# A change to a kernel

A Trainium2 kernel in raw Bass. Each change is traced through the code before it is run; then its result is given, and at the end why.

## The inputs

From the reference program:

~~~python
kernel_name = 'mk_adaln_d2_jaxref_r4_3f2461'
~~~

The reference program's inputs, by name, type and shape:

~~~text
L0_attn_query: float32 [8, 512, 256]
L0_attn_W_Q: float32 [16, 256, 1]
L0_attn_W_K: float32 [16, 256, 1]
L0_attn_W_V: float32 [16, 256, 64]
L0_attn_W_O: float32 [256, 64, 16]
L0_ffn_router_w: float32 [256, 4]
L0_ffn_router_b: float32 [4]
L0_ffn_w1: float32 [4, 256, 1024]
L0_ffn_w3: float32 [4, 256, 1024]
L0_ffn_w2: float32 [4, 1024, 256]
L0_c: float32 [8, 256]
L0_wmod: float32 [256, 1536]
L1_attn_w_qkvw: float32 [256, 1024]
L1_attn_w_out: float32 [256, 256]
L1_ffn_Wr: float32 [256, 8]
L1_ffn_br: float32 [8]
L1_ffn_W1: float32 [8, 256, 1024]
L1_ffn_W2: float32 [8, 1024, 256]
L1_c: float32 [8, 256]
L1_wmod: float32 [256, 1536]
~~~

## The kernel

This version passes the check below. Parts that the changes do not touch are left out, as marked.

~~~python
import math
import concourse.bass as bass
from concourse import mybir
fp32 = mybir.dt.float32
i32 = mybir.dt.int32
f16 = mybir.dt.float16
ALU = mybir.AluOpType
ACT = mybir.ActivationFunctionType
AX = mybir.AxisListType
B, S, D = 8, 512, 256
T = B * S
NT = T // 128
# ... lines 13 to 16 left out
KONST = 16
SIGNALS = """konst silu cT_ps cT modc_ps modc modr_ps modr modg gr_ps gr bn rs_v rs_a xn xT_ps v_a v_d hi lo qk_ps
# ... lines 19 to 25 stand in the diff
        self.e, self.passed = e, {}
    def wait_ge(self, sem, n):
        if self.passed.get(sem, 0) < n:
            self.passed[sem] = n
            self.e.wait_ge(sem, n)
# ... lines 31 to 38 left out
def bc(ap, axis, n):
    a = ap.unsqueeze(axis)
    shape = list(a.shape)
    shape[axis] = n
    return a.broadcast_to(shape)
def shaped(v, shape):
    if len(shape) == 1:
        return v
    names = "abcdef"[:len(shape)]
    return v.rearrange(f"p ({' '.join(names)}) -> p {' '.join(names)}", **dict(zip(names[1:], shape[1:])))
def program(nc, x_in, wqk_in, wv_in, wo_in, rw_in, rb_in, w1_in, w3_in, w2_in, c0_in, m0_in,
# ... lines 50 to 52 left out
    with ctx:
# ... lines 54 to 64 left out
        st_ow, ld_oi = slots("st_ow", 8), slots("ld_oi", 4)
        X = sb("X", [128, NT, D])
        BIG = sb("BIG", [128, BIGW])
        BIG16 = BIG[:, :].bitcast(f16)
        ident = sb("ident", [128, 128])
# ... lines 70 to 84 left out
        ps = [ctx.enter_context(nc.psum_tensor(f"ps{i}", [128, 512], fp32)) for i in range(8)]
        def view(off, *shape, dt=None, parts=128):
            n = math.prod(shape)
            words = n // 2 if dt == f16 else n
            assert off + words <= BIGW, (off, shape)
            v = BIG[0:parts, off:off + words]
            return shaped(v.bitcast(dt) if dt is not None else v, shape)
        class Area:
            def __init__(self, start):
                self.at = start
            def __call__(self, *shape, dt=None, parts=128):
                v = view(self.at, *shape, dt=dt, parts=parts)
                n = math.prod(shape)
                self.at += (n + 1) // 2 if dt == f16 else n
                return v
            def ring(self, n, *shape, dt=None):
                return [self(*shape, dt=dt) for _ in range(n)]
            def pair(self, *shape):
                return self(*shape, dt=f16), self(*shape, dt=f16)
            def pairs(self, n, *shape):
                return [self.pair(*shape) for _ in range(n)]
# ... lines 106 to 111 left out
        area = Area(22912)
# ... lines 113 to 118 left out
        area = Area(0)
# ... lines 120 to 129 left out
        area = Area(lap)
# ... lines 131 to 154 left out
        class Moe:
            def __init__(self, l, E, CH, w_rt, b_rt, gated):
# ... lines 157 to 194 left out
                self.HTT = area.ring(2, 4, 128, dt=f16)
                self.UP = area.ring(2, 1024)
                self.UPT = area.pairs(1 if l else 2, 8, 128)
                self.YO = area.ring(2, D)
                if l == 0:
                    self.st, self.hv = area.ring(2, 1024), area.pairs(2, 1024)
                area = Area(base)
                self.YI = area.ring(3, CH, 4, D)
# ... lines 203 to 210 left out
        M = [Moe(0, 4, 2, rw_in, rb_in, True), Moe(1, 8, 1, wr_in, br_in, False)]
        CV = [len(m.slabs) for m in M]
        per_layer = {n: 0 for n in SIGNALS}
        for n, total in dict(sc_ps=8, hr=2 * NT, hs_hi=NT, hs_lo=NT, hT_ps=NT, hT=NT, lg_ps=NT, rw_hi=1, rw_lo=1,
# ... lines 215 to 217 left out
                             g_ps=8, cb_a=NT, cb_m=NT, cb_x=NT, cv_hi=CV[0], cv_lo=CV[0]).items():
# ... lines 219 to 223 left out
        for l in range(2):
            NS = M[l].NS
            slot_base[l] = dict(
                hi=[0, 0, 0] if l == 0 else [16 * len(range(k, M[0].NS, 3)) for k in range(3)],
                y=[0, 0] if l == 0 else [16 * len(range(k, M[0].NS, 2)) for k in range(2)],
                yi=[0, 0, 0] if l == 0 else [32 * len(range(k, 8, 3)) for k in range(3)],
                hb=0 if l == 0 else 128, r=0 if l == 0 else 32, ew=0 if l == 0 else 512,
# ... lines 231 to 258 stand in the diff
            h0, b = 4 * (n // 4), n % 4
            return h_.rearrange("p k (h b t) -> p k h b t", h=16, b=4)[:, :, h0:h0 + 4, b, :]
        def heads_next(q):
            c, q2 = q // 8, q % 8
# ... lines 263 to 275 stand in the diff
            xv = x_in.rearrange("(t p) d -> p t d", p=128)
            def load_x(i):
                e.dma_start(X[:, 8 * i:8 * i + 8, :], xv[:, 8 * i:8 * i + 8, :]).then_inc(ld_x[i], 16)
# ... lines 279 to 283 left out
            e.dma_start(shaped(wst[:, 0:64], (2, 32)), wqk_in.rearrange("(k p) n -> p k n", p=128)).then_inc(ld_w, 16)
            e.dma_start(shaped(wst[:, 64:2112], (2, 1024)), wv_in.rearrange("(k p) n -> p k n", p=128)).then_inc(ld_w, 16)
            e.dma_start(shaped(wst[:, 2112:4160], (8, 256)), wo_in.rearrange("(k p) n -> p k n", p=128)).then_inc(ld_w, 16)
# ... lines 287 to 289 left out
            def convert_load(l, c):
                x, n, src, k, hf = M[l].slabs[c]
                st = M[0].st if l else cv_st
                if c >= 2:
                    sp.wait_ge(s["cv_lo"], at(l, "cv_lo") + c - 1)
                e.dma_start(shaped(st[c % 2], (k // 2, 2048 // k)),
                            src[:, hf * k // 2:(hf + 1) * k // 2, :]).then_inc(ld_cv[c % 2], 16)
            def convert_store(l, c):
                x, n, src, k, hf = M[l].slabs[c]
                pr = (cv_pr if l == 0 else M[0].hv)[c % 2]
                nslab = M[l].nslab
                sp.wait_ge(s["cv_lo"], at(l, "cv_lo") + c + 1)
# ... lines 302 to 313 left out
            def weights_in(l, i):
                if l and i >= 20:
                    i = i + 1 if i < 31 else 20
                n = M[l].E * M[l].span // 32
                for k in range(2):
# ... lines 319 to 324 stand in the diff
                e.dma_start(m.RWf, m.w_rt.rearrange("(k p) n -> p k n", p=128)).then_inc(ld_r, 16)
                e.dma_start(m.RB, m.b_rt.unsqueeze(0).broadcast_to([128, m.E])).then_inc(ld_r, 16)
            def rows_out(l, i):
                sp.wait_ge(s["hs_lo"], at(l, "hs_lo") + i + 1)
# ... lines 329 to 333 left out
            def rows_back(l, g):
                m = M[l]
                if g == 0:
                    for k in range(2):
                        sp.wait_ge(st_y[k], slot_base[l]["y"][k] + 16 * len(range(k, m.NS, 2)))
                if g >= 3:
                    sp.wait_ge(s["cb_x"], (NT if l else 0) + ((4 * (g - 3) + 4) // 2 if l else 4 * (g - 3) + 4))
                    if l:
                        sp.wait_ge(s["cb_y"], (4 * (g - 3) + 4) // 2)
                for c in range(m.CH):
                    e.dma_start(m.YI[g % 3][:, c], m.YTv[:, c, 4 * g:4 * g + 4, :]).then_inc(ld_yi[g % 3], 16)
            sp.wait_ge(s["rs_v"], 32)
            sp.wait_ge(s["pr_ps"], NT)
# ... lines 347 to 353 left out
            sp.wait_ge(s["rt"], rt_at[0, "yi"])
            for k in range(4):
                sp.wait_ge(st_hb[k], 128)
# ... lines 357 to 361 left out
            sp.wait_ge(s["dn_ps"], M[0].NS)
            sp.wait_ge(s["ut_lo"], 2 * M[0].NS)
            e.dma_start(awq, qkvw_in.rearrange("(k p) n -> p k n", p=128)).then_inc(ld_aw, 16)
            e.dma_start(awu, wout_in.rearrange("(k p) n -> p k n", p=128)).then_inc(ld_aw, 16)
            for i in range(NT):
                if i % 4 == 3 and i // 4 + 3 < NT // 4:
# ... lines 368 to 378 stand in the diff
                if i >= 4:
                    sp.wait_ge(s["o_lo"], i - 3)
                e.dma_start(OI[i % 4], OWv[i]).then_inc(ld_oi[i % 4], 16)
            for c in range(7):
                heads_out(c)
# ... lines 384 to 392 stand in the diff
                weights_in(1, t)
            for t in range(NT + 6):
# ... lines 395 to 402 left out
            for i in range(NT):
                if i % 4 == 3:
                    sp.wait_ge(s["cb_x"], NT + (i + 1) // 2)
                    sp.wait_ge(s["cb_y"], (i + 1) // 2)
                    e.dma_start(ov[:, i - 3:i + 1, :], X[:, i - 3:i + 1, :]).then_inc(st_o, 16)
                    if i // 4 + 3 < NT // 4:
                        rows_back(1, i // 4 + 3)
            sp.wait_ge(st_o, 16 * NT // 4)
        def tensor(e):
            pe = Lane(e)
            def mm(o, lhsT, rhs, start, stop):
                return e.matmul(o, lhsT, rhs, start=start, stop=stop, skip_group_check=True)
            pe.wait_ge(s["konst"], 2)
            pe.wait_ge(s["silu"], 1)
            for l in range(2):
                for k in range(2):
                    last = e.transpose(pT[:, l, k, :], CS[:, l, k * 128:(k + 1) * 128], ident[0:8, 0:8])
# ... lines 420 to 483 left out
            def values(i):
                for hf in range(2):
                    u = ("v", i, hf)
                    vr_free(u)
                    pe.wait_ge(s["w_lo"], 2)
                    pe.wait_ge(s["lo"], i + 1)
                    for k in range(2):
                        for p, (a, w) in enumerate(HALVES):
                            m = mm(ps[4 + vr_no[u] % 2][:, :], (hTh, hTl)[a][:, k, i * 128:(i + 1) * 128],
                                   Wv[w][:, k, hf * 512:hf * 512 + 512], k == 0 and p == 0, k == 1 and p == 2)
                    m.then_inc(s["V_ps"], 1)
# ... lines 495 to 497 left out
            for j in range(2):
                pe.wait_ge(s["ck_lo"], j + 1)
                for m2 in range(2):
                    s4 = cks[:, m2, j].rearrange("p (b c) n -> p b c n", c=4)
# ... lines 502 to 693 left out
            def norm_tick(bh, t):
                for k, n in steps(16, N_DEPTH[bh], t):
                    what = N_STAGE[bh].get(k)
                    g = 16 * bh + n
                    if what == "project":
# ... lines 699 to 715 stand in the diff
                else:
                    pe.wait_ge(s["n_lop"], 4 * (h // 4) + 4)
                for k in range(2):
                    for p, (a, w) in enumerate(HALVES):
# ... lines 720 to 747 stand in the diff
                if i % 4 == 3 and i // 4 + 3 < 8:
                    gate_back(0, i // 4 + 3)
                if 16 <= i:
# ... lines 751 to 767 stand in the diff
                        n = i + i // 4 + 1
                        if i % 4 == 0:
                            qb_free(n - 1)
                            gate(1, 0, ps[(1, 3)[(n - 1) % 2]], i // 4).then_inc(s["gt_ps"], 1)
                        qb_free(n)
                        pe.wait_ge(s["aw_lo"], 2)
                        pe.wait_ge(s["oT"], i + 1)
                        for kk in range(2):
                            for p, (a, w) in enumerate(HALVES):
                                m = mm(ps[(1, 3)[n % 2]][:, 0:256], OIT[i % 2][:, 2 * a + kk, :], Wu[w][:, kk, :],
                                       kk == 0 and p == 0, kk == 1 and p == 2)
                        m.then_inc(s["pd_ps"], 1)
                    if k == 3:
                        pe.wait_ge(s["o_lo"], i + 1)
# ... lines 782 to 788 stand in the diff
                        m.then_inc(s["oT_ps"], 1)
# ... lines 790 to 805 stand in the diff
            for t in range(NT + 6):
                if 12 + t < NT + 7:
                    tail_tick(12 + t)
# ... lines 809 to 816 left out
        def vector(e):
            dve = Lane(e)
            def tt(o, a, b, op):
                return e.tensor_tensor(o, a, b, op)
            def stats(n, i):
# ... lines 822 to 824 left out
                e.bn_stats(bnst[:, r, :], X[:, i, :]).then_inc(s["bn"], 1)
                dve.wait_ge(s["bn"], 2 * n + 1)
                e.bn_aggr(stat[:, i, :], bnst[:, r, :]).then_inc(s["bn"], 1)
                if n % 4 == 3:
                    g = n // 4
                    dve.wait_ge(s["bn"], 2 * n + 2)
                    e.tensor_scalar(rstd[:, i - 3:i + 1], stat[:, i - 3:i + 1, 1], 1e-5, None, ALU.add).then_inc(s["rs_v"], 1)
                    dve.wait_ge(s["rs_a"], g + 1)
                    e.reciprocal(rstd[:, i - 3:i + 1], rstd[:, i - 3:i + 1]).then_inc(s["rs_v"], 1)
            def xnorm(dst, i):
                return e.tensor_scalar(dst, X[:, i, :], stat[:, i, 0:1], rstd[:, i:i + 1], ALU.subtract, ALU.mult)
# ... lines 836 to 840 left out
            def mod_columns(l):
# ... lines 842 to 844 left out
                e.tensor_scalar(modT[:, l, 2:4, :], modT[:, l, 2:4, :], 1.0, None, ALU.add).then_inc(s["modc"], 1)
# ... lines 846 to 966 left out
            def pre_tick(l, t):
                m_ = M[l]
                for k, i in steps(NT, 7, t):
# ... lines 970 to 980 left out
                    h, sc = m_.HR[i % 4], ps[4 + b % 2]
# ... lines 982 to 1129 left out
            def experts(l):
                m_ = M[l]
                NS = m_.NS
                def gated(j, hf):
                    if m_.gated:
# ... lines 1135 to 1138 left out
                        tt(us, us, ps[idx % 4][:, :], ALU.mult).then_inc(s["um"], 1)
                def up_lo(j):
                    ut = m_.UPT[j % len(m_.UPT)]
                    for q in range(2):
                        dve.wait_ge(s["ut_hi"], at(l, "ut_hi") + 2 * j + q + 1)
                        tt(ut[1][:, 4 * q:4 * q + 4, :], ps[6 + (2 + 3 * j + q) % 2][:, :].rearrange("p (j n) -> p j n", j=4),
                           ut[0][:, 4 * q:4 * q + 4, :], ALU.subtract).then_inc(s["ut_lo"], 1)
# ... lines 1146 to 1154 left out
            def combine(l, i):
# ... lines 1156 to 1159 left out
                if m_.CH == 2:
                    e.scalar_tensor_tensor(out=y, in0=y4[:, 1, i % 4, :], scalar=m_.GV[1][:, i:i + 1], in1=y,
                                           op0=ALU.mult, op1=ALU.add).then_inc(s["cb_s"], 1)
                    dve.wait_ge(s["cb_s"], i + 1)
                dve.wait_ge(s["g_ps"], at(l, "g_ps") + i // 4 + 1)
                tt(y, y, gk[:, 0:256], ALU.mult).then_inc(s["cb_m"], 1)
                if l and i % 2 == 0:
                    dve.wait_ge(s["cb_m"], NT + i + 1)
                    tt(X[:, i, :], X[:, i, :], y, ALU.add).then_inc(s["cb_y"], 1)
# ... lines 1169 to 1172 left out
            def norm_tick(bh, t):
                for k, n in steps(16, N_DEPTH[bh], t):
# ... lines 1175 to 1181 stand in the diff
                        i = norm_tile(bh, n)
                        ring = xnr[bh]
                        dve.wait_ge(s["rs_v"], 32 + 2 * (i // 4) + 2)
# ... lines 1185 to 1233 stand in the diff
                if i:
                    dve.wait_ge(s["cb_x"], i)
                    stats(2 * NT + i - 1, i - 1)
                if i >= 16:
                    norm_tick(0, i - 16)
            for t in range(17, 24):
# ... lines 1240 to 1260 stand in the diff
                        if i % 2:
                            dve.wait_ge(s["wx_d"], i // 2 + 1)
                        else:
                            dve.wait_ge(s["wx"], i // 2 + 1)
                        stats(3 * NT + i, i)
                    if k == 6:
                        n = i + i // 4 + 1
                        dve.wait_ge(s["pd_ps"], i + 1)
                        dve.wait_ge(s["gs"], i // 4 + 1)
                        if i >= 2:
                            if i % 2:
                                dve.wait_ge(s["wx_d"], i // 2)
                            else:
                                dve.wait_ge(s["wx"], i // 2)
                        tt(YG1[i % 2], ps[(1, 3)[n % 2]][:, 0:256], GS[i // 4 % 2], ALU.mult).then_inc(s["wy"], 1)
# ... lines 1276 to 1287 stand in the diff
                pre_tick(1, t)
            routing(1)
# ... lines 1290 to 1293 left out
        def scalar(e):
            act = Lane(e)
            def copy(o, i):
                return e.activation(o, i, ACT.Copy)
# ... lines 1298 to 1304 left out
            def weight_hi(n):
                pair, a, b = weights0[n]
                act.wait_ge(ld_w, 48)
                copy(pair[0].rearrange(FLAT), wst[:, a:b]).then_inc(s["w_hi"], 1)
            for t in range(A_TICKS):
# ... lines 1310 to 1313 left out
                for k, n in steps(NT, 9, t):
                    if k == 4:
# ... lines 1316 to 1319 left out
                        copy(hTh[:, :, n * 128:(n + 1) * 128], vr0[n % 5]).then_inc(s["hi"], 1)
# ... lines 1321 to 1451 left out
            def combine(l, i):
# ... lines 1453 to 1456 left out
                e.activation(y, y, ACT.Copy, scale=m_.GV[0][:, i:i + 1]).then_inc(s["cb_a"], 1)
# ... lines 1458 to 1461 left out
            def norm_tick(bh, t):
                for k, n in steps(16, N_DEPTH[bh], t):
                    what = N_STAGE[bh].get(k)
                    g = 16 * bh + n
                    ring = vr1[bh]
                    v = ring[n % len(ring)]
                    if what == "project":
                        project(0, n)
                    if what == "fourth":
                        act.wait_ge(s["n_v"], 2 * g + 2)
                        if bh:
                            act.wait_ge(s["pj_ps"], 48 + 4 * (n // 4) + 4)
                        copy(place1(HFh, n), v.rearrange("p k (h t) -> p k h t", h=4)).then_inc(s["n_hi"], 1)
                    if what == "third":
                        b = norm_tile(bh, n) // 4
                        act.wait_ge(s["n_xT"], g + 1)
                        act.wait_ge(s["modc"], 4)
                        if n >= len(ring):
                            if bh:
                                act.wait_ge(s["n_lod"], n + 1 - len(ring))
# ... lines 1482 to 1505 stand in the diff
            for i in range(NT + 1):
                if i < NT:
# ... lines 1508 to 1510 left out
                if i >= 16:
                    norm_tick(0, i - 16)
            for t in range(17, 24):
# ... lines 1514 to 1529 stand in the diff
                        root(24 + i // 4, i)
                    if k == 5 and i % 4 == 0:
                        b = i // 4
                        act.wait_ge(s["gt_ps"], b + 1)
                        if b >= 2:
                            act.wait_ge(s["wy"], 4 * (b - 2) + 4)
                        copy(GS[b % 2], ps[(1, 3)[(i + b) % 2]][:, 0:256]).then_inc(s["gs"], 1)
                    if k == 4:
                        act.wait_ge(s["oT_ps"], i + 1)
                        if i >= 2:
                            act.wait_ge(s["pd_ps"], i - 1)
                        copy(OIT[i % 2], bank16(2)).then_inc(s["oT"], 1)
                    if k == 2:
                        act.wait_ge(ld_oi[i % 4], 16 * (i // 4 + 1))
                        if i >= 2:
                            act.wait_ge(s["oT_ps"], i - 1)
# ... lines 1546 to 1552 stand in the diff
                pre_tick(1, t)
            routing(1)
# ... lines 1555 to 1557 left out
        def gpsimd(e):
# ... lines 1559 to 1564 left out
            def tt(o, a, b, op):
                return e.tensor_tensor(o, a, b, op)
            e.memset(ident[:, :], 0.0).then_inc(k, 1)
            pool.wait_ge(k, 1)
            affine(ident[:, :], ALU.not_equal, 1.0, 0, [[-1, 128]], 1).then_inc(k, 1)
# ... lines 1570 to 1580 left out
            e.tensor_copy(ident16[:, :], ident[:, :]).then_inc(k, 1)
# ... lines 1582 to 1584 left out
            for t in range(A_TICKS):
                for st, n in steps(NT, 9, t):
                    if st == 6:
                        pool.wait_ge(s["hi"], n + 1)
                        cut = slice(n * 128, (n + 1) * 128)
                        tt(hTl[:, :, cut], vr0[n % 5], hTh[:, :, cut], ALU.subtract).then_inc(s["lo"], 1)
# ... lines 1591 to 1615 left out
            def routing(l):
# ... lines 1617 to 1622 left out
                for c in range(m_.CH):
                    for g in range(4):
# ... lines 1625 to 1627 left out
                        tt(a1[:, :, 0, :], a1[:, :, 0, :], bc(tile_no[:, c, 8 * g:8 * g + 8], 2, NS), ALU.mult).then_inc(s["a1_p"], 1)
# ... lines 1629 to 1652 left out
            def combine(l, i):
                y = M[l].YI[i // 4 % 3][:, 0, i % 4, :]
                if l == 0 or i % 2:
                    pool.wait_ge(s["cb_m"], at(l, "cb_m") + i + 1)
                    tt(X[:, i, :], X[:, i, :], y, ALU.add).then_inc(s["cb_x"], 1)
# ... lines 1658 to 1662 left out
            def norm_tick(t):
                for st, n in steps(16, N_DEPTH[0], t):
                    if N_STAGE[0].get(st) == "fifth":
                        pool.wait_ge(s["n_hi"], n + 1)
                        tt(place1(HFl, n), vr1[0][n % 3].rearrange("p k (h t) -> p k h t", h=4), place1(HFh, n), ALU.subtract).then_inc(s["n_lop"], 1)
            def products(q):
# ... lines 1669 to 1685 stand in the diff
                if i >= 16:
# ... lines 1687 to 1702 stand in the diff
                        pool.wait_ge(s["wy"], i + 1)
                        tt(X[:, i, :], X[:, i, :], YG1[i % 2], ALU.add).then_inc(s["wx"], 1)
                    if st == 2:
                        pool.wait_ge(s["o_hi"], i + 1)
# ... lines 1707 to 1713 stand in the diff
                pre_tick(1, t)
            routing(1)
# ... lines 1716 to 1724 left out
def lay_out(i, np):
    a = {k: np.ascontiguousarray(v) for k, v in i.items()}
    return {
        "x": a["L0_attn_query"].reshape(T, D),
        "wqk": np.ascontiguousarray(np.concatenate([a["L0_attn_W_Q"][:, :, 0], a["L0_attn_W_K"][:, :, 0]]).T),
        "wv": np.ascontiguousarray(a["L0_attn_W_V"].transpose(1, 0, 2).reshape(D, 1024)),
        "wo": np.ascontiguousarray(a["L0_attn_W_O"].transpose(2, 1, 0).reshape(1024, D)),
# ... lines 1732 to 1738 left out
def kernel(**inputs):
# ... lines 1740 to 1745 left out
    out = nc.dram_tensor("out_0", (T, D), fp32, kind="ExternalOutput").ap()
# ... lines 1747 to 1749 left out
~~~

## The check

Each version is built for the chip and then run in the instruction-level simulator with its race detector on. The run must end, and the outputs must be finite and agree with the reference within bounds. A version can fail by a data race, a semaphore race, a deadlock, NaN or inf, wrong values, a read of memory that it has not written, or a refusal by the build. The simulator fills memory that was never written with NaN and refuses most reads of bytes that still belong to an earlier tile. The race detector takes semaphore waits and drains, with what follows from them, as order. Queue order serves between TensorE's matmuls and transposes, except in the row-tile case below; on another engine it does not order a compute instruction's write after an earlier compute instruction's read, whatever the distance. It also counts as data races, when nothing orders them, two engines on one PSUM bank and 32-partition quadrant, reads included; two matmuls from different row tiles of one tiling mode into one bank and quadrant; and two Pool instructions in which different Q7 cores both read or both write the same 16 partitions, the cores being counted from each operand's start partition. A wait on an engine's compute instruction covers its earlier compute instructions. Most reads of SBUF or PSUM bytes last written under another tensor's name are refused, padding included.

## Change 1, to the kernel above

~~~diff
--- before.py
+++ after.py
@@ -19,7 +19,7 @@
 w_hi w_lo th ck_hi ck_lo kc_ps dn V_ps kvf kv_hi kv_lo cum cum_b rd hd hdT_ps ht_hi ht_lo pr_ps yg cv_hi cv_lo
 sc_ps hr hs_hi hs_lo hT_ps hT lg_ps rw_hi rw_lo rt rt_a rt_p rt_ps it a1_p mp_ps
 tn_ps hTc up_ps su um uT_ps ut_hi ut_lo dn_ps y g_ps cb_a cb_s cb_m cb_x cb_y
-aw_hi aw_lo n_xn n_xT n_v n_hi n_lop n_lod pj_ps qk pm pm_d s_ps sm df et vm vm_p vr tot_ps fin
+aw_hi aw_lo n_xn n_xT n_v n_hi n_lop n_lod pj_ps qk rl_ps qt seld pm pm_d s_ps sm mx_ps e_ps e_sb vm vm_p vr rcp fin
 o_hi o_lo oT_ps oT gt_ps gs pd_ps wy wx wx_d""".split()
 class Lane:
     def __init__(self, e):
@@ -231,28 +231,35 @@
                 cv=0 if l == 0 else 16 * (CV[0] // 2), sv=0 if l == 0 else 32 * (CV[0] // 2))
         area = Area(0)
         HFh, HFl = area.pair(2, 2048)
-        QK = area.ring(2, 16, 256)
-        PB = area.ring(3, 2, 16, 64)
+        KQ = area(16, 128)
+        VW = area.ring(3, 16, 128)
+        PB = area.ring(3, 4, 2, 256)
         Wq, Wu = area.pair(2, 1024), area.pair(2, 256)
+        YG1 = [view(area.at + 256 * n, D) for n in range(2)]
         xnr, vr1 = area.ring(3, D), area.ring(3, 2, 128)
         SM = area.ring(4, 2, 16)
-        RS = area(16, 16)
-        awq = PB[0].rearrange('p q k f -> p (q k f)').rearrange('p (a b) -> p a b', a=2)
-        awu = PB[1].rearrange('p q k f -> p (q k f)')[:, 0:512].rearrange('p (a b) -> p a b', a=2)
+        negid, seld = area(128), area(32)
+        awq = PB[0].rearrange('p b r f -> p (b r f)').rearrange('p (a b) -> p a b', a=2)
+        awu = PB[1].rearrange('p b r f -> p (b r f)')[:, 0:512].rearrange('p (a b) -> p a b', a=2)
         assert area.at <= 4 * 3 * 2048
-        PV = area(2, 1024)
-        ET = area.ring(2, 16, 16, 16)
-        DF = area.ring(2, 2, 16, 16)
-        OB = area.ring(2, 16, 64)
+        PV = area.ring(2, 2, 16, 5, 16)
+        OB = area.ring(2, 16, 16, 5)
+        QT = area.ring(2, 4, 2, 16, 16)
+        OF = [area(16, 64), view(35968, 16, 64)]
+        assert area.at <= 35968
+        area = Area(36992)
         xnr = [xnr, xnr + [view(area.at + 256 * n, D) for n in range(4)]]
-        vr1 = [vr1, vr1 + [view(area.at + 256 * n, 2, 128) for n in range(4, 11)]]
+        vr1 = [vr1, vr1 + [view(area.at + 256 * n, 2, 128) for n in range(4, 10)]]
         OI, OIP, OIT = area.ring(4, D), area.ring(2, 2, D, dt=f16), area.ring(2, 4, 128, dt=f16)
-        YG1, GS = area.ring(2, D), area.ring(2, D)
+        GS = area.ring(2, D)
+        EB = (5, 7)
         OW = dram("OW", [T * 4, 64])
         OWv = OW.rearrange("(t p r) f -> t p (r f)", p=128, r=4)
         N_DEPTH = (9, 10)
         N_STAGE = ({0: "first", 1: "second", 2: "third", 3: "fourth", 4: "fifth", 8: "project"},
                    {0: "first", 2: "second", 4: "third", 5: "fourth", 9: "fifth"})
+        def n_bank(g):
+            return 6 if g >= 16 else 6 + g % 2
         def norm_tile(bh, n):
             return 16 * bh + 4 * (n % 4) + n // 4
         def place1(h_, n):
@@ -263,13 +270,17 @@
             if c == 7:
                 return range(0)
             if c == 3:
-                return range(4 * (q2 - 2), 4 * (q2 - 2) + 4) if 2 <= q2 < 6 else range(0)
-            return range(3 * (q2 - 1), 3 * (q2 - 1) + 3 + (q2 == 5)) if 1 <= q2 < 6 else range(0)
+                return {3: range(0, 4), 4: range(4, 10), 5: range(10, 16)}.get(q2, range(0))
+            return range(3 * q2, min(3 * q2 + 3, 16)) if q2 < 6 else range(0)
         NQ = 64
         def pm_by(q):
-            return ("d", "d") if q == 0 else ("d", "p") if q == 1 else ("p", "p")
+            return ("d", "p") if q < 2 else ("p", "p")
         pm_p = [sum(pm_by(r).count("p") for r in range(q + 1)) for q in range(NQ)]
         pm_v = [sum(pm_by(r).count("d") for r in range(q + 1)) for q in range(NQ)]
+        def vm_cut(q):
+            return 8 if q < 61 else 0
+        vm_n = [sum(2 if vm_cut(r) else 1 for r in range(q + 1)) for q in range(NQ)]
+        N_FIRST, N_LAST = 20, 27
         ov = out.rearrange("(t p) d -> p t d", p=128)
         def sync(e):
             sp = Lane(e)
@@ -319,6 +330,8 @@
                     sp.wait_ge(st_cv[k], slot_base[l]["sv"] + 32 * (CV[l] // 2))
                 if l and i == 20:
                     sp.wait_ge(s["pd_ps"], NT)
+                    sp.wait_ge(s["wx"], NT // 2)
+                    sp.wait_ge(s["wx_d"], NT // 2)
                 e.dma_start(BIG16[:, i * n:(i + 1) * n], WD[l][:, i * n:(i + 1) * n]).then_inc(ld_ew, 16)
             def router_in(l):
                 m = M[l]
@@ -368,11 +381,11 @@
                     rows_back(0, i // 4 + 3)
             def heads_out(c):
                 bh, ci = c // 4, c % 4
-                sp.wait_ge(s["fin"], 3 * c + 3)
+                sp.wait_ge(s["fin"], 2 * c + 2)
                 for b in range(4):
                     r0 = (ci * 8 + bh * 4 + b) * 512
                     e.dma_start(OW[r0:r0 + 512, :].rearrange("(h t) f -> t h f", t=32),
-                                OB[c % 2][32 * b:32 * b + 32, :, :]).then_inc(st_ow[c], 16)
+                                OF[c % 2][32 * b:32 * b + 32, :, :]).then_inc(st_ow[c], 16)
             def out_in(i):
                 c = 4 * ((i % 8) // 4) + i // 8
                 sp.wait_ge(st_ow[c], 64)
@@ -384,9 +397,9 @@
             for t in range(6):
                 out_in(t)
             heads_out(7)
-            sp.wait_ge(s["fin"], 24)
-            sp.wait_ge(s["tot_ps"], 8)
-            sp.wait_ge(s["et"], 64)
+            sp.wait_ge(s["fin"], 16)
+            sp.wait_ge(s["vr"], NQ)
+            sp.wait_ge(s["mx_ps"], NQ)
             router_in(1)
             for t in range(6):
                 out_in(6 + t)
@@ -699,17 +712,25 @@
                         project(0, n)
                     if what == "second":
                         pe.wait_ge(s["n_xn"], g + 1)
-                        if g >= 2:
+                        if bh:
+                            pe.wait_ge(s["n_v"], 2 * g)
+                        elif g >= 2:
                             pe.wait_ge(s["n_v"], 2 * g - 2)
                         for kk in range(2):
                             xn = xnr[bh][n % len(xnr[bh])]
-                            m = e.transpose(ps[6 + g % 2][:, kk * 128:(kk + 1) * 128], xn[:, kk * 128:(kk + 1) * 128], ident[:, :])
+                            m = e.transpose(ps[n_bank(g)][:, kk * 128:(kk + 1) * 128], xn[:, kk * 128:(kk + 1) * 128], ident[:, :])
                         m.then_inc(s["n_xT"], 1)
+            def pj_free(n):
+                if n >= 2:
+                    c, h = (n - 2) // 20, (n - 2) % 20
+                    if h < 16:
+                        pe.wait_ge(s["qk"], 2 * (16 * c + h) + 2)
+                    else:
+                        pe.wait_ge(s["qt"], 4 * c + h - 15)
             def project(c, h):
-                n = 16 * c + h
                 bh, ci = c // 4, c % 4
-                if n >= 2:
-                    pe.wait_ge(s["qk"], n - 1)
+                n = 20 * c + h
+                pj_free(n)
                 pe.wait_ge(s["aw_lo"], 1)
                 if bh:
                     pe.wait_ge(s["n_lod"], 4 * (h // 4) + 4)
@@ -720,28 +741,35 @@
                         m = mm(ps[n % 2][:, 0:256], (HFh, HFl)[a][:, k, 128 * h:128 * h + 128], Wq[w][:, k, 256 * ci:256 * ci + 256],
                                k == 0 and p == 0, k == 1 and p == 2)
                 m.then_inc(s["pj_ps"], 1)
+            def turn_qk(c):
+                pe.wait_ge(s["qk"], 32 * c + 32)
+                src = KQ.rearrange("p h (s f d) -> p d s h f", s=2, d=4)
+                for b in range(4):
+                    n = 20 * c + 16 + b
+                    pj_free(n)
+                    for d in range(4):
+                        m = mm(shaped(ps[n % 2][32 * d:32 * d + 32, :], (2, 16, 16)), ident[32 * b:32 * b + 32, 32 * b:32 * b + 32],
+                               src[32 * b:32 * b + 32, d], True, True)
+                    m.then_inc(s["rl_ps"], 1)
             def scores(q):
                 if q >= NQ:
                     return
                 if pm_by(q).count("d"):
                     pe.wait_ge(s["pm_d"], pm_v[q])
-                if pm_by(q).count("p"):
-                    pe.wait_ge(s["pm"], pm_p[q])
+                pe.wait_ge(s["pm"], pm_p[q])
                 if q >= 3:
-                    pe.wait_ge(s["df"], q - 2)
+                    pe.wait_ge(s["e_sb"], q - 2)
                 else:
                     pe.wait_ge(s["cb_m"], NT)
-                pv = PB[q % 3].rearrange("p q k (f d) -> p (q k f) d", d=4)
-                for d in range(4):
-                    m = mm(ps[2 + q % 3][:, :], ident[:, :], pv[:, :, d], d == 0, d == 3)
+                    pe.wait_ge(s["seld"], 4)
+                for b in range(4):
+                    m = mm(ps[2 + q % 3][32 * b:32 * b + 32, :], seld, PB[q % 3][:, b].rearrange("p r f -> p (r f)"), True, False)
                 m.then_inc(s["s_ps"], 1)
-            def totals(c):
-                pe.wait_ge(s["et"], 8 * c + 8)
-                if c:
-                    pe.wait_ge(s["fin"], 3 * c - 2)
-                for k in range(16):
-                    m = mm(ps[5][:, 0:256], ident[:, :], ET[c % 2][:, k].rearrange("p q f -> p (q f)"), k == 0, k == 15)
-                m.then_inc(s["tot_ps"], 1)
+            def less_max(q):
+                if q >= NQ:
+                    return
+                pe.wait_ge(s["sm"], q + 1)
+                mm(shaped(ps[2 + q % 3][:, :], (2, 16, 16)), negid, bc(SM[q % 4], 2, 16), False, True).then_inc(s["mx_ps"], 1)
             for g in range(3):
                 gate_back(0, g)
             for i in range(NT + 1):
@@ -751,17 +779,20 @@
                     norm_tick(0, i - 16)
             for t in range(17, 24):
                 norm_tick(0, t)
+            turn_qk(0)
             scores(0)
             scores(1)
+            less_max(0)
             for q in range(NQ):
+                less_max(q + 1)
                 scores(q + 2)
                 for h in heads_next(q):
                     project(q // 8 + 1, h)
-                if 22 <= q < 32:
+                if N_FIRST <= q < N_LAST:
                     for n in range(4):
-                        norm_tick(1, 4 * (q - 22) + n)
-                if q % 8 == 7:
-                    totals(q // 8)
+                        norm_tick(1, 4 * (q - N_FIRST) + n)
+                if q % 8 == 5 and q < 56:
+                    turn_qk(q // 8 + 1)
             def tail_tick(t):
                 for k, i in steps(NT, 8, t):
                     if k == 5:
@@ -782,7 +813,7 @@
                         if i:
                             pe.wait_ge(s["oT"], i)
                         else:
-                            pe.wait_ge(s["df"], NQ)
+                            pe.wait_ge(s["e_sb"], NQ)
                         flat = OIP[i % 2].rearrange(FLAT)
                         for kk in range(4):
                             m = e.transpose(bank16(2)[:, kk, :], flat[:, kk * 128:(kk + 1) * 128], ident16[:, :])
@@ -790,16 +821,17 @@
             def qb_free(n):
                 n -= 2
                 if n < 0:
-                    pe.wait_ge(s["df"], NQ)
-                    pe.wait_ge(s["qk"], 128)
+                    pe.wait_ge(s["e_sb"], NQ)
+                    pe.wait_ge(s["qk"], 256)
+                    pe.wait_ge(s["qt"], 32)
                 elif n % 5 == 0:
                     pe.wait_ge(s["gs"], n // 5 + 1)
                 else:
                     pe.wait_ge(s["wy"], n - n // 5)
             for t in range(6):
                 tail_tick(t)
-            pe.wait_ge(s["et"], NQ)
-            pe.wait_ge(s["fin"], 24)
+            pe.wait_ge(s["vr"], NQ)
+            pe.wait_ge(s["fin"], 16)
             scale_rows(1, 0)
             for t in range(6, 12):
                 tail_tick(t)
@@ -1175,7 +1207,7 @@
                     what = N_STAGE[bh].get(k)
                     g = 16 * bh + n
                     if what == "fifth" and bh:
-                        v, r = vr1[1][n % 10], n
+                        v = vr1[1][n % len(vr1[1])]
                         dve.wait_ge(s["n_hi"], g + 1)
                         tt(place1(HFl, n), v.rearrange("p k (h t) -> p k h t", h=4), place1(HFh, n), ALU.subtract).then_inc(s["n_lod"], 1)
                     if what == "first":
@@ -1185,49 +1217,42 @@
                         if n >= len(ring):
                             dve.wait_ge(s["n_xT"], g + 1 - len(ring))
                         xnorm(ring[n % len(ring)], i).then_inc(s["n_xn"], 1)
-            def products(q, half):
-                c, q2 = q // 8, q % 8
-                dve.wait_ge(s["qk"], 16 * c + 16)
+            def products(q, r):
+                dve.wait_ge(s["qt"], 4)
                 dve.wait_ge(s["aw_lo"], 2)
-                qk = QK[c % 2]
-                tt(PB[q % 3][:, half], bc(qk[:, 2 * q2 + half, 0:64], 1, 16), qk[:, :, 64:128], ALU.mult).then_inc(s["pm_d"], 1)
-            def soft(q):
+                tt(PB[q][:, :, r].rearrange("p b (k f) -> p b k f", k=16),
+                   bc(QT[0][:, :, 0, 2 * q + r, :], 2, 16), QT[0][:, :, 1], ALU.mult).then_inc(s["pm_d"], 1)
+            def top(q):
                 if q >= NQ:
                     return
-                s4 = ps[2 + q % 3][:, :].rearrange("p (q k f) -> p q k f", q=2, k=16)
                 dve.wait_ge(s["s_ps"], q + 1)
                 if q >= 4:
-                    dve.wait_ge(s["df"], q - 3)
-                e.tensor_reduce(SM[q % 4], s4.rearrange("p q k f -> p q f k"), AX.X, ALU.max).then_inc(s["sm"], 1)
-                dve.wait_ge(s["sm"], q + 1)
+                    dve.wait_ge(s["mx_ps"], q - 3)
+                e.tensor_reduce(SM[q % 4], shaped(ps[2 + q % 3][:, :], (2, 16, 16)).rearrange("p r k f -> p r f k"),
+                                AX.X, ALU.max).then_inc(s["sm"], 1)
+            def values(q, r):
+                n = 16 if r == 0 else vm_cut(q)
+                if not n:
+                    return
+                dve.wait_ge(s["e_ps"], q + 1)
                 if q >= 2:
-                    dve.wait_ge(s["et"], q - 1)
-                tt(DF[q % 2], s4, bc(SM[q % 4], 2, 16), ALU.subtract).then_inc(s["df"], 1)
-            def values(q):
+                    dve.wait_ge(s["vr"], q - 1)
+                et = shaped(ps[EB[q % 2]][:, :], (2, 16, 16))[:, r].rearrange("p k f -> p f k")
+                v = VW[q // 8 % 3][:, :, 0:64].rearrange("p k (f d) -> p f d k", d=4)
+                tt(PV[q % 2][:, r, 0:n, 0:4, :], bc(et[:, 0:n], 2, 4), v[:, 0:n], ALU.mult).then_inc(s["vm"], 1)
+            def sums(q):
+                if q < 0:
+                    return
                 c, q2 = q // 8, q % 8
-                et, qk, ob = ET[c % 2], QK[c % 2], OB[c % 2]
-                dve.wait_ge(s["et"], q + 1)
-                if q:
-                    dve.wait_ge(s["vr"], q)
-                for r in range(2 if q < 61 else 1):
-                    tt(PV[:, r].rearrange("p (f d k) -> p f d k", f=16, d=4), bc(et[:, :, 2 * q2 + r, :].rearrange("p k f -> p f k"), 2, 4),
-                       qk[:, :, 128:192].rearrange("p k (f d) -> p f d k", d=4), ALU.mult).then_inc(s["vm"], 1)
-                dve.wait_ge(s["vm"], 2 * q + 2 if q < 61 else 122 + (q - 60))
-                if q >= 61:
-                    dve.wait_ge(s["vm_p"], q - 60)
+                dve.wait_ge(s["vm"], vm_n[q])
+                dve.wait_ge(s["vm_p"], q + 1)
+                dve.wait_ge(s["e_sb"], q + 1)
                 if q2 == 0 and c >= 2:
-                    dve.wait_ge(st_ow[c - 2], 64)
-                e.tensor_reduce(ob[:, 2 * q2:2 * q2 + 2, :], PV.rearrange("p q (n k) -> p (q n) k", k=16), AX.X, ALU.add).then_inc(s["vr"], 1)
-            def finish(c):
-                ob, qk = OB[c % 2], QK[c % 2]
-                dve.wait_ge(s["tot_ps"], c + 1)
-                e.reciprocal(RS.rearrange("p q f -> p (q f)"), ps[5][:, 0:256]).then_inc(s["fin"], 1)
-                dve.wait_ge(s["fin"], 3 * c + 1)
-                dve.wait_ge(s["vr"], 8 * c + 8)
-                o4 = ob.rearrange("p q (f d) -> p q f d", d=4)
-                tt(o4, o4, bc(RS, 3, 4), ALU.mult).then_inc(s["fin"], 1)
-                dve.wait_ge(s["fin"], 3 * c + 2)
-                tt(ob, ob, qk[:, :, 192:256], ALU.mult).then_inc(s["fin"], 1)
+                    dve.wait_ge(s["fin"], 2 * (c - 2) + 1)
+                e.tensor_reduce(OB[c % 2][:, 2 * q2:2 * q2 + 2], PV[q % 2], AX.X, ALU.add).then_inc(s["vr"], 1)
+                if q2 == 7:
+                    dve.wait_ge(s["vr"], q + 1)
+                    e.reciprocal(OB[c % 2][:, :, :, 4], OB[c % 2][:, :, :, 4]).then_inc(s["rcp"], 1)
             for i in range(NT + 1):
                 if i < NT:
                     combine(0, i)
@@ -1240,21 +1265,24 @@
                 norm_tick(0, t)
             dve.wait_ge(s["cb_x"], NT)
             products(0, 0)
-            products(0, 1)
             products(1, 0)
-            soft(0)
+            top(0)
             for q in range(NQ):
-                if 22 <= q < 32:
-                    norm_tick(1, 4 * (q - 22))
-                soft(q + 1)
-                if 22 <= q < 32:
-                    norm_tick(1, 4 * (q - 22) + 1)
-                    norm_tick(1, 4 * (q - 22) + 2)
-                values(q)
-                if 22 <= q < 32:
-                    norm_tick(1, 4 * (q - 22) + 3)
-                if q % 8 == 0 and q:
-                    finish(q // 8 - 1)
+                busy = N_FIRST <= q < N_LAST
+                t = 4 * (q - N_FIRST)
+                if busy:
+                    norm_tick(1, t)
+                top(q + 1)
+                if busy:
+                    norm_tick(1, t + 1)
+                values(q, 0)
+                if busy:
+                    norm_tick(1, t + 2)
+                values(q, 1)
+                if busy:
+                    norm_tick(1, t + 3)
+                sums(q - 1)
+            sums(NQ - 1)
             def tail_tick(t):
                 for k, i in steps(NT, 8, t):
                     if k == 7:
@@ -1276,12 +1304,9 @@
                         if i % 2:
                             dve.wait_ge(s["wy"], i + 1)
                             tt(X[:, i, :], X[:, i, :], YG1[i % 2], ALU.add).then_inc(s["wx_d"], 1)
-            for t in range(6):
+            for t in range(12):
                 tail_tick(t)
-            finish(7)
-            for t in range(6, 12):
-                tail_tick(t)
-            dve.wait_ge(s["et"], NQ)
+            dve.wait_ge(s["fin"], 16)
             for t in range(NT + 6):
                 if 12 + t < NT + 7:
                     tail_tick(12 + t)
@@ -1482,24 +1507,34 @@
                             else:
                                 act.wait_ge(s["n_lop"], n + 1 - len(ring))
                         for kk in range(2):
-                            e.activation(v[:, kk, :], ps[6 + g % 2][:, kk * 128:(kk + 1) * 128], ACT.Identity,
+                            e.activation(v[:, kk, :], ps[n_bank(g)][:, kk * 128:(kk + 1) * 128], ACT.Identity,
                                          bias=modT[:, 1, kk, b:b + 1], scale=modT[:, 1, 2 + kk, b:b + 1]).then_inc(s["n_v"], 1)
             def project(c, h):
-                n = 16 * c + h
-                act.wait_ge(s["pj_ps"], n + 1)
-                if c >= 2:
-                    act.wait_ge(s["fin"], 3 * (c - 2) + 3)
-                copy(QK[c % 2][:, h, :], ps[n % 2][:, 0:256]).then_inc(s["qk"], 1)
-            def soft(q):
+                n = 20 * c + h
+                act.wait_ge(s["pj_ps"], 16 * c + h + 1)
+                if c:
+                    act.wait_ge(s["rl_ps"], 4 * c)
+                if c >= 3:
+                    act.wait_ge(s["fin"], 2 * (c - 3) + 2)
+                copy(KQ[:, h, :], ps[n % 2][:, 0:128]).then_inc(s["qk"], 1)
+                copy(VW[c % 3][:, h, :], ps[n % 2][:, 128:256]).then_inc(s["qk"], 1)
+            def turn_qk(c):
+                for b in range(4):
+                    act.wait_ge(s["rl_ps"], 4 * c + b + 1)
+                    if c >= 2:
+                        act.wait_ge(s["pm"], pm_p[8 * (c - 2) + 7])
+                    copy(QT[c % 2][:, b].rearrange("p s h f -> p (s h f)"), ps[(20 * c + 16 + b) % 2][:, :]).then_inc(s["qt"], 1)
+            def powers(q):
                 if q >= NQ:
                     return
-                c, q2 = q // 8, q % 8
-                act.wait_ge(s["df"], q + 1)
-                if q2 == 0 and c >= 2:
-                    act.wait_ge(s["tot_ps"], c - 1)
-                    act.wait_ge(s["vr"], 8 * (c - 2) + 8)
-                e.activation(ET[c % 2][:, :, 2 * q2:2 * q2 + 2, :].rearrange("p k q f -> p q k f"), DF[q % 2],
-                             ACT.Exp, scale=0.5).then_inc(s["et"], 1)
+                act.wait_ge(s["mx_ps"], q + 1)
+                if q >= 2:
+                    act.wait_ge(s["vm"], vm_n[q - 2])
+                    act.wait_ge(s["vr"], q - 1)
+                sc = ps[2 + q % 3][:, :]
+                e.activation(ps[EB[q % 2]][:, :], sc, ACT.Exp, scale=0.5).then_inc(s["e_ps"], 1)
+                e.activation(PV[q % 2][:, :, :, 4, :].rearrange("p r f k -> p r k f"), shaped(sc, (2, 16, 16)),
+                             ACT.Exp, scale=0.5).then_inc(s["e_sb"], 1)
             act.wait_ge(ld_aw, 32)
             copy(Wq[0].rearrange(FLAT), awq.rearrange(FLAT)).then_inc(s["aw_hi"], 1)
             copy(Wu[0].rearrange(FLAT), awu.rearrange(FLAT)).then_inc(s["aw_hi"], 1)
@@ -1514,16 +1549,17 @@
                 norm_tick(0, t)
             act.wait_ge(s["cb_x"], NT)
             act.wait_ge(s["cb_m"], NT)
-            soft(0)
+            turn_qk(0)
+            powers(0)
             for q in range(NQ):
+                powers(q + 1)
                 for h in heads_next(q):
                     project(q // 8 + 1, h)
-                if 22 <= q < 32:
-                    norm_tick(1, 4 * (q - 22))
-                soft(q + 1)
-                if 22 <= q < 32:
-                    for n in range(1, 4):
-                        norm_tick(1, 4 * (q - 22) + n)
+                if N_FIRST <= q < N_LAST:
+                    for n in range(4):
+                        norm_tick(1, 4 * (q - N_FIRST) + n)
+                if q % 8 == 5 and q < 56:
+                    turn_qk(q // 8 + 1)
             def tail_tick(t):
                 for k, i in steps(NT, 8, t):
                     if k == 7 and i % 4 == 3:
@@ -1546,7 +1582,7 @@
                         copy(OIP[i % 2][:, 0, :], OI[i % 4]).then_inc(s["o_hi"], 1)
             for t in range(12):
                 tail_tick(t)
-            act.wait_ge(s["fin"], 24)
+            act.wait_ge(s["fin"], 16)
             for t in range(NT + 6):
                 if 12 + t < NT + 7:
                     tail_tick(12 + t)
@@ -1669,17 +1705,40 @@
                 if q >= NQ:
                     return
                 c, q2 = q // 8, q % 8
-                qk = QK[c % 2]
+                qt = QT[c % 2]
                 for r in range(2):
                     if pm_by(q)[r] == "p":
-                        pool.wait_ge(s["qk"], 16 * c + 16)
+                        pool.wait_ge(s["qt"], 4 * c + 4)
                         if q >= 3:
                             pool.wait_ge(s["s_ps"], q - 2)
-                        tt(PB[q % 3][:, r], bc(qk[:, 2 * q2 + r, 0:64], 1, 16), qk[:, :, 64:128], ALU.mult).then_inc(s["pm"], 1)
+                        tt(PB[q % 3][:, :, r].rearrange("p b (k f) -> p b k f", k=16), bc(qt[:, :, 0, 2 * q2 + r, :], 2, 16),
+                           qt[:, :, 1], ALU.mult).then_inc(s["pm"], 1)
+            def values(q):
+                n = vm_cut(q)
+                pool.wait_ge(s["e_sb"], q + 1)
+                if q >= 2:
+                    pool.wait_ge(s["vr"], q - 1)
+                v = VW[q // 8 % 3][:, :, 0:64].rearrange("p k (f d) -> p f d k", d=4)
+                tt(PV[q % 2][:, 1, n:16, 0:4, :], bc(PV[q % 2][:, 1, n:16, 4, :], 2, 4), v[:, n:16], ALU.mult).then_inc(s["vm_p"], 1)
+            def finish(c, what):
+                o = OF[c % 2].rearrange("p q (f d) -> p q f d", d=4)
+                if what == "divide":
+                    pool.wait_ge(s["rcp"], c + 1)
+                    if c >= 2:
+                        pool.wait_ge(st_ow[c - 2], 64)
+                    tt(o, OB[c % 2][:, :, :, 0:4], bc(OB[c % 2][:, :, :, 4], 3, 4), ALU.mult).then_inc(s["fin"], 1)
+                else:
+                    pool.wait_ge(s["fin"], 2 * c + 1)
+                    tt(OF[c % 2], OF[c % 2], VW[c % 3][:, :, 64:128], ALU.mult).then_inc(s["fin"], 1)
             pool.wait_ge(s["aw_hi"], 1)
             tt(Wq[1].rearrange(FLAT), awq.rearrange(FLAT), Wq[0].rearrange(FLAT), ALU.subtract).then_inc(s["aw_lo"], 1)
             pool.wait_ge(s["aw_hi"], 2)
             tt(Wu[1].rearrange(FLAT), awu.rearrange(FLAT), Wu[0].rearrange(FLAT), ALU.subtract).then_inc(s["aw_lo"], 1)
+            e.tensor_scalar(negid, ident[:, :], -1.0, None, ALU.mult).then_inc(s["seld"], 1)
+            tt(seld, ident[:, 0:32], ident[:, 32:64], ALU.add).then_inc(s["seld"], 1)
+            for d in (2, 3):
+                pool.wait_ge(s["seld"], d)
+                tt(seld, seld, ident[:, 32 * d:32 * d + 32], ALU.add).then_inc(s["seld"], 1)
             for i in range(NT + 1):
                 if i < NT:
                     combine(0, i)
@@ -1687,16 +1746,18 @@
                     norm_tick(i - 16)
             for t in range(17, 24):
                 norm_tick(t)
+            pool.wait_ge(s["cb_x"], NT)
+            products(0)
             products(1)
             for q in range(NQ):
                 products(q + 2)
-                if q >= 61:
-                    c, q2 = q // 8, q % 8
-                    pool.wait_ge(s["et"], q + 1)
-                    pool.wait_ge(s["vr"], q)
-                    tt(PV[:, 1].rearrange("p (f d k) -> p f d k", f=16, d=4),
-                       bc(ET[c % 2][:, :, 2 * q2 + 1, :].rearrange("p k f -> p f k"), 2, 4),
-                       QK[c % 2][:, :, 128:192].rearrange("p k (f d) -> p f d k", d=4), ALU.mult).then_inc(s["vm_p"], 1)
+                values(q)
+                if q % 8 == 1 and q > 8:
+                    finish(q // 8 - 1, "divide")
+                if q % 8 == 2 and q > 8:
+                    finish(q // 8 - 1, "weigh")
+            finish(7, "divide")
+            finish(7, "weigh")
             def tail_tick(t):
                 for st, i in steps(NT, 8, t):
                     if st == 6 and i % 2 == 0:
@@ -1707,7 +1768,7 @@
                         tt(OIP[i % 2][:, 1, :], OI[i % 4], OIP[i % 2][:, 0, :], ALU.subtract).then_inc(s["o_lo"], 1)
             for t in range(12):
                 tail_tick(t)
-            pool.wait_ge(s["fin"], 24)
+            pool.wait_ge(s["fin"], 16)
             for t in range(NT + 6):
                 if 12 + t < NT + 7:
                     tail_tick(12 + t)
~~~

### Trace

1. The diff, hunk by hunk.
 - SIGNALS: drops df, et, tot_ps; adds rl_ps, qt, seld, mx_ps, e_ps, e_sb, rcp.
 - Layout: KQ, VW ring 3, PB, PV ring 2, OB, QT, OF, negid, seld; YG1 moved; EB = (5, 7); new `n_bank`.
 - Tables: `heads_next`, `pm_by`, `vm_cut`, N_FIRST = 20, N_LAST = 27.
 - Sync: weights_in waits on wx and wx_d; heads_out and router_in use new counts.
 - PE: norm_tick "second" wait, pj_free, project, turn_qk, scores, less_max, main loop, tail waits.
 - DVE: products, top, values, sums, main loop, tail.
 - ACT: norm "third" bank, project, turn_qk, powers, main loop.
 - Pool: products, values, finish, seld and negid build, main loop.

2. Projection banks. `n = 20 * c + h` alternates banks 0 and 1. `pj_free(n)` waits for the copy of n-2: qk counts two per head, `2 * (16 * c + h) + 2`, and for h ≥ 16 qt is `4 * c + h - 15`. For c=0, b=0, n=16: n-2=14 gives qk ≥ 30, head 14's second copy. For b=2, n=18: n-2=16 gives qt ≥ 1. Row tiles b=0 and b=2 share bank 0, and the ACT copy that waited rl_ps stands between them. Ordered.

3. KQ and VW reuse. KQ is rewritten for c ≥ 1 behind `act.wait_ge(s["rl_ps"], 4 * c)`, and turn_qk adds 4 per chunk, so chunk c-1 has been read. VW[c % 3] for c ≥ 3 waits fin ≥ 2(c-3)+2, the "weigh" of chunk c-3; that follows rcp, which follows every sums of the chunk, which waited vm and vm_p. Covered.

4. Score banks 2 to 4. scores(q) opens with start=True on each quadrant with the [128, 32] seld, top(q) reads after s_ps, and less_max(q) adds onto the same bank after sm ≥ q+1. The Trainium skill's PSUM page has first_mm clear the bits of the bank and quadrants written, and a later write without it accumulate, so the four column tiles followed by one full write give score minus maximum. scores(q) waits e_sb ≥ q-2, which covers powers(q-3). No overlap remains.

5. Banks 5 and 7, and PV. powers(q) waits vm_n[q-2] and vr ≥ q-1 before writing bank EB[q%2] and column 4 of PV. For q=2: vm ≥ vm_n[0] = 2 and vr ≥ 1. Does the second norm half still write bank 7? `n_bank` returns 6 for g ≥ 16, so bank 7 is free by then. The half-0 use of bank 7 ends before the chunk-0 projections, whose operands depend on n_v.

6. seld and negid: Pool builds both, four increments in all, and scores(0) waits seld ≥ 4. Both are written under their own views before the first matmul that uses them. In the changed lines PSUM is written by matmul, transpose and ACT in fp32, and Pool touches no PSUM operand in the printed lines.

7. The norm_tick wait on PE was tightened for one bank: `if bh: pe.wait_ge(s["n_v"], 2 * g)`. n_v gets two increments per item, from the two activations of "third". For bh=1, n=1: g=17, so n_v ≥ 34. Half 0 supplies 32, so item 0 of half 1 must have finished "third" on ACT. The old wait was 2g-2 = 32.

8. When do those stages run? The stage table for bh=1 is `{0: "first", 2: "second", 4: "third", 5: "fourth", 9: "fifth"}`. The body of `steps` is left out, but the 24 ticks of half 0 match 16 items at depth 9 with stage k of item n at tick n+k. "second" of item n is then PE tick n+2, and "third" of item n-1 is ACT tick n+3. PE at tick T therefore needs ACT to have reached tick T+1.

9. Where do ticks cross an iteration? Both engines run ticks 4(q-20) to 4(q-20)+3 at the end of iteration q. PE tick 3 is the last of q=20 and handles "second" of item 1. It needs "third" of item 0, which is ACT tick 4, the first tick of q=21.

10. Can ACT reach tick 4 while PE stands at tick 3? ACT's iteration q=21 opens with `powers(q + 1)`, that is powers(22), whose first line is `act.wait_ge(s["mx_ps"], q + 1)` with value 23. mx_ps comes only from less_max. One call precedes the loop, and each iteration calls `less_max(q + 1)`: by the start of PE iteration 20 calls 0 to 21 have been issued, 22 increments. The 23rd is less_max(22), at the top of PE iteration 21, behind PE tick 3 on the same queue.

11. Could a wait be skipped or met another way? `Lane.wait_ge` drops only a value already passed; PE's earlier n_v waits reach at most 32, so 34 is emitted. No other printed line increments n_v or mx_ps. DVE and Pool cannot help: "first" of items 0 to 3 is ready, but "third" of item 0 sits on ACT behind powers(22). The cycle is PE (n_v ≥ 34) → ACT tick 4 → powers(22) (mx_ps ≥ 23) → PE less_max(22) → behind PE tick 3.

12. Check against the old pairing: n_v ≥ 2g-2 needed item n-2, whose "third" is ACT tick n+2, the same tick as PE's. That stayed inside one iteration, so this cycle is new with the single bank and the 2g wait.

13. Remaining places. Half-1 "fourth" waits pj_ps ≥ 52 to 64; chunk 3's heads are projected at q = 16 to 21, so that alone would not block. weights_in now waits for wx and wx_d because YG1 lies in the weight region, which closes that overwrite. heads_out(c) waits fin ≥ 2c+2, matching two finish steps per chunk. Whether the five-axis reduce input of sums collapses at the builder does not show in the printed lines; it is contiguous over all free axes.

14. Weighing: the accesses followed through q < 20 are ordered by their semaphores, and no printed operand is plainly illegal. The cycle at q=20 depends on no timing, since each of its links is an in-order queue or a single-source count. The forecast is a stall with PE on n_v and ACT on mx_ps, and the other engines waiting behind them.

Verdict before the run: it deadlocks (chance of passing: 4 in 100).

### Result

The version deadlocked.

~~~text
DeadlockException: Deadlock detected!
simulate(): machine quiescent with 14 timeline(s) still parked — deadlock:
  Core 0: ACT waits for PE, PE waits for ACT.
  Core 0: ACT is stuck at I-9340 (EventSemaphore, just before kernel.py:1535): mx_ps (Sem192) is 22 and must be >= 23. PE I-32653 (Matmult, kernel.py:427) would add 1, but comes 2 instructions after I-32650, where PE is stuck; 41 more instructions would add to it.
  Core 0: PE is stuck at I-32650 (Matmult, kernel.py:721): n_v (Sem179) is 32 and must be >= 34. ACT I-9347 (Activation, kernel.py:1510) would add 1, but comes 5 instructions after I-9340, where ACT is stuck; 31 more instructions would add to it.
  Core 0: SP is stuck at I-4644 (DMACopy, kernel.py:387): fin (Sem199) is 4 and must be >= 6. PL I-6236 (TensorTensor, kernel.py:1602) would add 1, but comes 18 instructions after I-6210, where PL is stuck; 11 more instructions would add to it.
  Core 0: PL is stuck at I-6210 (EventSemaphore, just before kernel.py:1602): qt (Sem186) is 12 and must be >= 16. ACT I-9366 (Activation, kernel.py:1322) would add 1, but comes 17 instructions after I-9340, where ACT is stuck; 19 more instructions would add to it.
  Core 0: DVE is stuck at I-2947 (TensorScalarPtr,
~~~

## Trying a fix

Steps 7 to 11 found it: PE holds n_v 32 against 34, ACT mx_ps 22 against 23; the DVE line is cut. Stage 4 for "third" set against the `2 * g` wait is at fault. Stage 3 puts the needed read in PE's tick; bank 6 stays guarded.

~~~diff
--- before.py
+++ after.py
@@ -258,5 +258,5 @@
         N_DEPTH = (9, 10)
         N_STAGE = ({0: "first", 1: "second", 2: "third", 3: "fourth", 4: "fifth", 8: "project"},
-                   {0: "first", 2: "second", 4: "third", 5: "fourth", 9: "fifth"})
+                   {0: "first", 2: "second", 3: "third", 5: "fourth", 9: "fifth"})
         def n_bank(g):
             return 6 if g >= 16 else 6 + g % 2
~~~

PE tick T now needs ACT tick T, which needs only PE tick T-1; both lie behind less_max(q+1) already issued, so the cycle opens. The vr1 ring still holds: item n's "third" needs the "fifth" of n-9, DVE tick n. Depth and counts stay. Chunks 4 to 7 and the tail, with its reused banks and the moved YG1, have not run and may hide a second fault. Chance of passing: 76 in 100.

The patched version passed the check.

The run bears out the cause and the forecast; chunks 4 to 7 and the tail finished too, with no second fault. The patch cures the cycle and keeps the single bank and its wait; it gives up one tick of slack before "third". "ACT tick T, which needs only PE tick T-1" is too narrow: "third" also waits `n_lod` from n = 9, and "fourth" waits `pj_ps`. Ticks rest on the left-out `steps`. Not run on a chip.

## Why change 1 failed

The rule comes from the code: where each semaphore's next increment sits behind the other engine's wait on an in-order queue, neither arrives. Before the change, the `2 * g - 2` wait and two banks left one item of slack, which hid the late "third". The Trainium skill's TensorE page keeps matmuls in program order and makes ScalarE strict FIFO, so a chip would likely hang too (not run).

The trace in hindsight. The trace's forecast was right, by the real cause; steps 7 to 9, step 11 and the rest of step 10 decided it.

Step 10 is false in "by the start of PE iteration 20 calls 0 to 21 have been issued, 22 increments": by then calls 0 to 20 are issued, 21 increments, and less_max(21) inside that iteration makes 22.

Step 5 is false in "The half-0 use of bank 7 ends before the chunk-0 projections": `8: "project"` puts project(0, 0) at tick 8, while item 15's transpose into bank 7 comes at tick 16.

Step 8 inferred the left-out `steps` from tick counts; the stuck values and the passing run agree. Step 13's doubt about the reduce operand of `sums` is settled: the patched version was built and passed.

To carry over. When a change tightens a wait between engines, as a smaller ring can require, find where the other engine issues the increment now needed, and check that it does not fall behind a wait that only later instructions of the blocked engine can meet; in a pipelined loop, compare the ticks of the two stages across the iteration boundary.
